# A change to a kernel

A Trainium2 kernel in raw Bass. Each change is traced through the code before it is run; then its result is given, and at the end why.

## The kernel

This version passes the check below. Lines that stand in the diff are not repeated here, as marked.

~~~python
import concourse.bass as bass
from concourse import mybir
from contextlib import ExitStack
# ... lines 4 to 14 stand in the diff
    f32 = mybir.dt.float32
    f32r = mybir.dt.float32r
    u8 = mybir.dt.uint8
    u32 = mybir.dt.uint32
    ALU = mybir.AluOpType
    ACT = mybir.ActivationFunctionType
    AX = mybir.AxisListType
# ... lines 22 to 42 stand in the diff
    def after(tile, n):
        return (tile[0], tile[1] + n)
    def exists(tile):
# ... lines 46 to 51 stand in the diff
            return stack.enter_context(nc.sbuf_tensor(name, shape, dt))
        def ps(name, shape):
# ... lines 54 to 82 stand in the diff
        iota8 = sb("iota8", [P, E])
        neg_half = sb("neg_half", [P, 1])
        stats1 = sb("stats1", [P, 12])
        mean_var1 = sb("mean_var1", [P, 2])
        var_eps1 = sb("var_eps1", [P, 1])
        rstd1 = sb("rstd1", [P, 1])
        stats2 = sb("stats2", [P, 12])
        mean_var2 = sb("mean_var2", [P, 2])
        var_eps2 = sb("var_eps2", [P, 1])
        rstd2 = sb("rstd2", [P, 1])
        s_part = sb("s_part", [P, M])
        s_all = sb("s_all", [P, M])
        neg_max = sb("neg_max", [P, 1])
        e_all = sb("e_all", [P, M])
        e_split = sb("e_split", [P, 2 * M], f32r)
        e_sum = sb("e_sum", [P, 1])
        e_inv = sb("e_inv", [P, 1])
        e_scale = sb("e_scale", [P, 1])
        eT = sb("eT", [P, P], f32r)
        top8 = sb("top8", [P, 8])
        top8_at = sb("top8_at", [P, 8], u32)
        top2_at = sb("top2_at", [P, 2])
        gate_num = sb("gate_num", [P, 2])
        gate_den = sb("gate_den", [P, 1])
        gate_inv = sb("gate_inv", [P, 1])
        gate = sb("gate", [P, 2])
        gate_a = sb("gate_a", [P, E])
        gate_b = sb("gate_b", [P, E])
        w_dense = sb("w_dense", [P, E])
# ... lines 112 to 141 stand in the diff
        ctx_split = sem("ctx_split")
# ... lines 143 to 152 stand in the diff
        e_split_done = sem("e_split_done")
        eT_done = sem("eT_done")
        eT_copied = sem("eT_copied")
        readout_done = sem("readout_done")
        x1_done = sem("x1_done")
        ln2_step = sem("ln2_step")
        rstd2_done = sem("rstd2_done")
        xn2_done = sem("xn2_done")
        x2T_done = sem("x2T_done")
        x2T_hi_done = sem("x2T_hi_done")
        x2T_split = sem("x2T_split")
        lr_done = sem("lr_done")
        router_step = sem("router_step")
        gate_exp_done = sem("gate_exp_done")
        h_done = sem("h_done")
        hT_done = sem("hT_done")
# ... lines 169 to 175 stand in the diff
        def _(sp):
# ... lines 177 to 202 stand in the diff
                if j == 0 and exists((b, TPB)):
                    sp.wait_ge(ctx_split, b + 1)
                    sp.wait_ge(mask_step, b * 3 + 3)
                    load_ctx(b + 1)
            with sp.Fori(0, NB - 1) as b:
                for j in range(TPB):
                    step((b, j))
            for j in range(TPB):
                step((NB - 1, j))
            for s in range(XS):
                sp.wait_ge(stored[s], 16 * NT // XS)
        @block.gpsimd
        def _(pool):
            pool.memset(ident[:, :], 0.0).then_inc(ident_zeroed, 1)
            pool.wait_ge(ident_zeroed, 1)
            pool.affine_select(out=ident[:, :], in_=ident[:, :], compare_op=ALU.not_equal, fill=1.0,
                               base=0, pattern=[[-1, P]], channel_multiplier=1).then_inc(constants_ready, 1)
            for e in range(E):
                pool.memset(iota8[:, e:e + 1], float(e)).then_inc(constants_ready, 1)
            pool.memset(gate_num[:, 0:1], 1.0).then_inc(constants_ready, 1)
            pool.memset(neg_half[:, :], -0.5).then_inc(constants_ready, 1)
            pool.wait_ge(constants_ready, E + 3)
            def rstd(tile, var_eps, out_, steps, done):
                pool.wait_ge(steps, count(tile, 4, 4))
                pool.tensor_tensor(out_[:, :], var_eps[:, :], neg_half[:, :], ALU.pow).then_inc(done, 1)
            def norm1(tile):
                rstd(tile, var_eps1, rstd1, ln1_step, rstd1_done)
            def norm2(tile):
                rstd(tile, var_eps2, rstd2, ln2_step, rstd2_done)
            def step(tile):
                if exists(after(tile, 2)):
                    norm1(after(tile, 2))
                if exists(after(tile, 1)):
                    norm2(after(tile, 1))
            norm1((0, 0))
            norm1((0, 1))
            norm2((0, 0))
            with pool.Fori(0, NB - 1) as b:
                for j in range(TPB):
                    step((b, j))
            for j in range(TPB):
                step((NB - 1, j))
# ... lines 245 to 263 stand in the diff
                act.wait_ge(x1_done, count(tile, 2))
                act.wait_ge(eT_done, count(tile, 1))
                act.activation(e_all[:, :], s_all[:, :], ACT.Exp, bias=neg_max[:, :],
                               accum_out=e_sum[:, :]).then_inc(exp_done, 1)
                act.activation(e_split[:, 0:M], s_all[:, :], ACT.Exp, bias=neg_max[:, :]).then_inc(exp_done, 1)
# ... lines 269 to 275 stand in the diff
                    act.copy(chunks(xT2_hi[:, tile[1] % 2], i), half(tp_ps, i)).then_inc(x2T_hi_done, 1)
            def gate_exp(tile):
                act.wait_ge(router_step, count(tile, 9, 1))
                act.activation(gate_num[:, 1:2], top8[:, 0:1], ACT.Exp, bias=top8[:, 1:2],
# ... lines 280 to 322 stand in the diff
            for j in range(TPB):
                step((NB - 1, j))
# ... lines 325 to 372 stand in the diff
                                  negate=True).then_inc(softmax_step, 1)
            def softmax_split(tile):
                dve.wait_ge(exp_done, count(tile, 2, 2))
                dve.tensor_tensor(e_split[:, M:2 * M], e_all[:, :], e_split[:, 0:M].bitcast(f32),
                                  ALU.subtract).then_inc(e_split_done, 1)
                dve.reciprocal(e_inv[:, :], e_sum[:, :]).then_inc(softmax_step, 1)
                dve.wait_ge(softmax_step, count(tile, 5, 4))
                dve.tensor_tensor(e_scale[:, :], e_inv[:, :], any_valid[:, :], ALU.mult).then_inc(softmax_step, 1)
            def add_readout(tile):
                dve.wait_ge(softmax_step, count(tile, 5, 5))
                for i in range(2):
                    xh = half(x[:, slot(tile), :], i)
                    dve.wait_ge(readout_done, count(tile, 2, i + 1))
                    dve.scalar_tensor_tensor(out=xh, in0=half(ro_ps, i), scalar=e_scale[:, :], in1=xh,
# ... lines 387 to 393 stand in the diff
                dve.tensor_scalar(xn2[:, :], x[:, slot(tile), :], mean_var2[:, 0:1], rstd2[:, :],
                                  ALU.subtract, ALU.mult).then_inc(xn2_done, 1)
            def x2T_low(tile):
                k = tile[1] % 2
                for i in range(2):
                    dve.wait_ge(x2T_hi_done, count(tile, 2, i + 1))
# ... lines 400 to 406 stand in the diff
                dve.wait_ge(router_step, count(tile, 9, 1))
                dve.sem_inc(waits_alone, 1)
                dve.max_index(top8_at[:, :], top8[:, :], logits).then_inc(router_step, 1)
                dve.wait_ge(router_step, count(tile, 9, 2))
                dve.tensor_copy(top2_at[:, :], top8_at[:, 0:2]).then_inc(router_step, 1)
            def router_gate(tile):
                dve.wait_ge(gate_exp_done, count(tile, 1, 1))
                dve.tensor_scalar_add(gate_den[:, :], gate_num[:, 1:2], 1.0).then_inc(router_step, 1)
                dve.wait_ge(router_step, count(tile, 9, 4))
                dve.reciprocal(gate_inv[:, :], gate_den[:, :]).then_inc(router_step, 1)
                dve.wait_ge(router_step, count(tile, 9, 5))
                dve.tensor_scalar(gate[:, :], gate_num[:, :], gate_inv[:, :], SCALING, ALU.mult, ALU.mult)\
                   .then_inc(router_step, 1)
                dve.wait_ge(router_step, count(tile, 9, 6))
                dve.tensor_scalar(gate_a[:, :], iota8[:, :], top2_at[:, 0:1], gate[:, 0:1], ALU.is_equal, ALU.mult)\
                   .then_inc(router_step, 1)
                dve.tensor_scalar(gate_b[:, :], iota8[:, :], top2_at[:, 1:2], gate[:, 1:2], ALU.is_equal, ALU.mult)\
                   .then_inc(router_step, 1)
                dve.wait_ge(router_step, count(tile, 9, 8))
                dve.tensor_tensor(w_dense[:, :], gate_a[:, :], gate_b[:, :], ALU.add).then_inc(router_step, 1)
                dve.wait_ge(router_step, count(tile, 9, 9))
                dve.tensor_tensor(h[:, :].rearrange("p (e r) -> p e r", r=R),
                                  lr_ps[:, 0:ER].rearrange("p (e r) -> p e r", r=R),
                                  w_dense[:, :].unsqueeze(2).to_broadcast([P, E, R]),
# ... lines 431 to 503 stand in the diff
            for j in range(TPB):
# ... lines 505 to 536 stand in the diff
                    pe.wait_ge(ctx_split, b + j // TPB + 1)
                pe.wait_ge(eT_copied, count(tile, 1, 1))
                for i in range(2):
                    pe.matmul(half(ro_ps, i), eT[:, :], half(ctx_hi, i), start=True, stop=False)
                    pe.matmul(half(ro_ps, i), eT[:, :], half(ctx_lo, i), start=False, stop=True)\
                      .then_inc(readout_done, 1)
            def x2_transposes(tile):
# ... lines 544 to 607 stand in the diff
                    step((b, j))
            for j in range(TPB):
                step((NB - 1, j))
def kernel(x, ctx_2048, mask_BxS2_bk0, L0_ffn_weight, L0_ffn_lora_A, L0_ffn_lora_B, L0_ffn_router_w):
    import numpy as np
    import concourse.bacc as bacc
    from concourse import mybir as mb
    from concourse.bass_utils import run_bass_kernel_spmd
    P = 128
    def by_contraction(a):
        n, d = a.shape
        return np.ascontiguousarray(a.T.reshape(d // P, P, n).transpose(1, 0, 2))
    x, ctx, mask = np.asarray(x), np.asarray(ctx_2048), np.asarray(mask_BxS2_bk0)
    weight, lora_a, lora_b, router = (
        np.asarray(a) for a in (L0_ffn_weight, L0_ffn_lora_A, L0_ffn_lora_B, L0_ffn_router_w))
# ... lines 623 to 635 stand in the diff
    args = [nc.dram_tensor(f"in_{n}", a.shape, mb.dt.from_np(a.dtype), kind="ExternalInput").ap()
            for n, a in arrays.items()]
    out = nc.dram_tensor("out", (B * S // P, P, O), mb.dt.float32, kind="ExternalOutput").ap()
    xattn_lora_moe_kernel(nc, *args, out)
    r = run_bass_kernel_spmd(nc, [{f"in_{n}": a for n, a in arrays.items()}], core_ids=[0])
    return r.results[0]["out"].reshape(B, S, O)
~~~

## The check

Each version is built for the chip and then run in the instruction-level simulator with its race detector on. The run must end, and the outputs must be finite and agree with the reference within bounds. A version can fail by a data race, a semaphore race, a deadlock, NaN or inf, wrong values, a read of memory that it has not written, or a refusal by the build. The simulator fills memory that was never written with NaN and refuses most reads of bytes that still belong to an earlier tile.

## Change 1, to the kernel above

~~~diff
--- before.py
+++ after.py
@@ -4,11 +4,10 @@
 def xattn_lora_moe_kernel(
     nc: bass.Bass,
     x_in: bass.AP,
+    xT_in: bass.AP,
     ctx_in: bass.AP,
-    ctxT_in: bass.AP,
     mask_in: bass.AP,
     wT_in: bass.AP,
-    lrT_in: bass.AP,
     bT_in: bass.AP,
     out: bass.AP,
 ):
@@ -22,21 +21,27 @@
     P = 128
     NT, _, D = x_in.shape
     NB, M, _ = ctx_in.shape
-    O = wT_in.shape[2]
-    LR = lrT_in.shape[2]
-    ER = bT_in.shape[0]
+    ER, O = bT_in.shape
+    WC = wT_in.shape[2]
+    LR = WC - O
     E = LR - ER
     R = ER // E
     C = D // P
     HC = C // 2
     H = 512
     TPB = NT // NB
+    T2 = 2 * P
     XS = 4
     EPS = 1e-5
     SCALING = 2.0
     SCALE = float(D) ** -0.5
     MASKED = 1e30
     assert D == 2 * H and O == 2 * H and M * 2 == P and ER == P and TPB % XS == 0
+    SIDE = WC // 6 * 2
+    W0 = O - 2 * SIDE
+    GROUPS = [(0, W0 + LR), (W0 + LR, SIDE), (W0 + LR + SIDE, SIDE)]
+    OUTS = [(0, W0), (W0, SIDE), (W0 + SIDE, SIDE)]
+    G = len(GROUPS)
     def count(tile, per, more=0):
         b, j = tile
         return b * (TPB * per) + (j * per + more)
@@ -46,6 +51,9 @@
         return not isinstance(tile[0], int) or tile[0] * TPB + tile[1] < NT
     def slot(tile):
         return tile[1] % XS
+    def pairs(tile, per, more=0):
+        b, j = tile
+        return b * (TPB // 2 * per) + (j // 2 * per + more)
     stack = ExitStack()
     with stack:
         def sb(name, shape, dt=f32):
@@ -54,29 +62,29 @@
             return stack.enter_context(nc.psum_tensor(name, shape, f32))
         def sem(name):
             return stack.enter_context(nc.semaphore(name))
-        w_hi = sb("w_hi", [P, C, O], f32r)
-        w_lo = sb("w_lo", [P, C, O], f32r)
-        lr_hi = sb("lr_hi", [P, C, LR], f32r)
-        lr_lo = sb("lr_lo", [P, C, LR], f32r)
+        w_hi = sb("w_hi", [P, C, WC], f32r)
+        w_lo = sb("w_lo", [P, C, WC], f32r)
         b_hi = sb("b_hi", [P, O], f32r)
         b_lo = sb("b_lo", [P, O], f32r)
-        w_raw = sb("w_raw", [P, 3, O])
-        lr_raw = sb("lr_raw", [P, C, LR])
+        w_raw = [sb(f"w_raw{i}", [P, C, GROUPS[0][1]]) for i in range(2)]
         b_raw = sb("b_raw", [P, O])
         ctxT = sb("ctxT", [P, C, 2 * M], f32r)
         ctx_hi = sb("ctx_hi", [P, D], f32r)
         ctx_lo = sb("ctx_lo", [P, D], f32r)
-        ctxT_raw = sb("ctxT_raw", [P, C, M])
         ctx_raw = sb("ctx_raw", [P, D])
+        ctx_centred = sb("ctx_centred", [P, D])
+        ctx_stats = sb("ctx_stats", [P, 12])
+        ctx_mean_var = sb("ctx_mean_var", [P, 2])
         mask_raw = sb("mask_raw", [P, M], u8)
         mask_f = sb("mask_f", [P, M])
         mask_bias = sb("mask_bias", [P, M])
         any_valid = sb("any_valid", [P, 1])
         x = sb("x", [P, XS, D])
-        xn1 = sb("xn1", [P, D])
         xn2 = sb("xn2", [P, D])
-        xT1_hi = sb("xT1_hi", [P, C, P], f32r)
-        xT1_lo = sb("xT1_lo", [P, C, P], f32r)
+        xT_raw = sb("xT_raw", [P, 2, C, T2])
+        xT_hi = sb("xT_hi", [P, C, T2], f32r)
+        xT_lo = sb("xT_lo", [P, C, T2], f32r)
+        sT = sb("sT", [P, T2])
         xT2_hi = sb("xT2_hi", [P, 2, C, P], f32r)
         xT2_lo = sb("xT2_lo", [P, 2, C, P], f32r)
         ident = sb("ident", [P, P])
@@ -112,30 +120,37 @@
         h = sb("h", [P, ER])
         hT_hi = sb("hT_hi", [P, P], f32r)
         hT_lo = sb("hT_lo", [P, P], f32r)
-        base_ps = ps("base_ps", [P, O])
-        lr_ps = ps("lr_ps", [P, H])
+        base_ps = [ps(f"base_ps{g}", [P, H]) for g in range(G)]
         s_ps = ps("s_ps", [P, H])
         ro_ps = ps("ro_ps", [P, D])
         tp_ps = ps("tp_ps", [P, D])
+        st_ps = ro_ps[:, 0:2 * M]
+        et_ps = ro_ps[:, H:H + P]
+        lr_ps = base_ps[0][:, W0:W0 + LR]
         def half(t, i):
             return t[:, i * H:(i + 1) * H]
         def chunks(t, i):
             return t[:, i * HC:(i + 1) * HC, :].rearrange("p c n -> p (c n)")
+        def both_rows(t, i):
+            return half(t, i).rearrange("p (c k m) -> p c k m", c=HC, k=2)[:, :, 0, :]
+        def w_columns(t, g):
+            c0, n = GROUPS[g]
+            return t[:, :, c0:c0 + n]
         x_loaded = [sem(f"x_loaded{s}") for s in range(XS)]
         stored = [sem(f"stored{s}") for s in range(XS)]
-        ctx_loaded = [sem(f"ctx_loaded{i}") for i in range(4)]
-        w_loaded = [sem(f"w_loaded{c}") for c in range(C)]
-        lr_loaded = sem("lr_loaded")
+        xT_loaded = [sem(f"xT_loaded{i}") for i in range(2)]
+        ctx_loaded = [sem(f"ctx_loaded{i}") for i in range(3)]
+        w_loaded = [sem(f"w_loaded{g}") for g in range(G)]
         b_loaded = sem("b_loaded")
         constants_ready = sem("constants_ready")
         ident_zeroed = sem("ident_zeroed")
         waits_alone = sem("waits_alone")
         w_hi_done = sem("w_hi_done")
         w_split = sem("w_split")
-        lr_hi_done = sem("lr_hi_done")
-        lr_split = sem("lr_split")
         b_hi_done = sem("b_hi_done")
         b_split = sem("b_split")
+        ctx_step = sem("ctx_step")
+        ctxT_done = sem("ctxT_done")
         ctxT_hi_done = sem("ctxT_hi_done")
         ctxT_split = sem("ctxT_split")
         ctx_hi_done = sem("ctx_hi_done")
@@ -143,10 +158,10 @@
         mask_step = sem("mask_step")
         ln1_step = sem("ln1_step")
         rstd1_done = sem("rstd1_done")
-        xn1_done = sem("xn1_done")
-        x1T_done = sem("x1T_done")
-        x1T_hi_done = sem("x1T_hi_done")
-        x1T_split = sem("x1T_split")
+        xT_hi_done = sem("xT_hi_done")
+        xT_split = sem("xT_split")
+        sT_done = sem("sT_done")
+        sT_copied = sem("sT_copied")
         scores_done = sem("scores_done")
         softmax_step = sem("softmax_step")
         exp_done = sem("exp_done")
@@ -169,7 +184,7 @@
         hT_hi_done = sem("hT_hi_done")
         hT_split = sem("hT_split")
         base_done = sem("base_done")
-        FREE = 2
+        FREE = G
         out_done = sem("out_done")
         block = stack.enter_context(nc.Block())
         @block.sync
@@ -177,26 +192,36 @@
             def load_x(tile):
                 b, j = tile
                 sp.dma_start(x[:, slot(tile), :], x_in[b * TPB + j]).then_inc(x_loaded[slot(tile)], 16)
+            def load_xT(tile):
+                b, j = tile
+                k = j // 2 % 2
+                sp.dma_start(xT_raw[:, k], xT_in[b * (TPB // 2) + j // 2]).then_inc(xT_loaded[k], 16)
             def load_ctx(b):
-                sp.dma_start(ctxT_raw[:, :, :], ctxT_in[b]).then_inc(ctx_loaded[0], 16)
-                sp.dma_start(ctx_raw[0:M, :], ctx_in[b]).then_inc(ctx_loaded[1], 16)
-                sp.dma_start(ctx_raw[M:P, :], ctx_in[b]).then_inc(ctx_loaded[2], 16)
-                sp.dma_start(mask_raw[:, :], mask_in[b].partition_broadcast(P)).then_inc(ctx_loaded[3], 16)
+                sp.dma_start(ctx_raw[0:M, :], ctx_in[b]).then_inc(ctx_loaded[0], 16)
+                sp.dma_start(ctx_raw[M:P, :], ctx_in[b]).then_inc(ctx_loaded[1], 16)
+                sp.dma_start(mask_raw[:, :], mask_in[b].partition_broadcast(P)).then_inc(ctx_loaded[2], 16)
+            def load_w(g):
+                c0, n = GROUPS[g]
+                sp.dma_start(w_raw[g % 2][:, :, 0:n], wT_in[:, :, c0:c0 + n]).then_inc(w_loaded[g], 16)
+            load_ctx(0)
+            load_xT((0, 0))
             load_x((0, 0))
-            load_ctx(0)
-            sp.dma_start(lr_raw[:, :, :], lrT_in).then_inc(lr_loaded, 16)
-            for c in range(C):
-                if c >= 3:
-                    sp.wait_ge(w_split, c - 2)
-                sp.dma_start(w_raw[:, c % 3, :], wT_in[:, c, :]).then_inc(w_loaded[c], 16)
-                if c == 2:
-                    sp.dma_start(b_raw[:, :], bT_in).then_inc(b_loaded, 16)
-                    for j in range(1, XS):
-                        load_x((0, j))
+            load_w(0)
+            load_w(1)
+            load_x((0, 1))
+            sp.dma_start(b_raw[:, :], bT_in).then_inc(b_loaded, 16)
+            sp.wait_ge(w_split, 1)
+            load_w(2)
+            load_xT((0, 2))
+            for j in range(2, XS):
+                load_x((0, j))
             def step(tile):
                 b, j = tile
-                sp.wait_ge(out_done, count(tile, 2, FREE + 2))
+                sp.wait_ge(out_done, count(tile, G, FREE + G))
                 sp.dma_start(out[b * TPB + j], x[:, slot(tile), :]).then_inc(stored[slot(tile)], 16)
+                if j % 2 == 0 and exists(after(tile, 4)):
+                    sp.wait_ge(xT_split, pairs(tile, 1, 2))
+                    load_xT(after(tile, 4))
                 if exists(after(tile, XS)):
                     sp.wait_ge(stored[slot(tile)], b * (16 * TPB // XS) + 16 * (j // XS + 1))
                     load_x(after(tile, XS))
@@ -245,19 +270,24 @@
         @block.scalar
         def _(act):
             def ctxT_high(b):
+                for i in range(2):
+                    act.wait_ge(ctxT_done, b * 2 + i + 1)
+                    act.copy(ctxT[:, i * HC:(i + 1) * HC, 0:M], both_rows(tp_ps, i)).then_inc(ctxT_hi_done, 1)
+            def ctx_high(b):
                 act.wait_ge(ctx_loaded[0], b * 16 + 16)
-                act.wait_ge(scores_done, count((b, 0), 1))
-                act.copy(ctxT[:, :, 0:M], ctxT_raw[:, :, :]).then_inc(ctxT_hi_done, 1)
-            def ctx_high(b):
                 act.wait_ge(ctx_loaded[1], b * 16 + 16)
-                act.wait_ge(ctx_loaded[2], b * 16 + 16)
                 act.wait_ge(readout_done, count((b, 0), 2))
                 act.copy(ctx_hi[:, :], ctx_raw[:, :]).then_inc(ctx_hi_done, 1)
-            def x1T_high(tile):
+            def xT_high(tile):
+                b, j = tile
+                k = j // 2 % 2
+                act.wait_ge(xT_loaded[k], b * (16 * TPB // 4) + 16 * (j // 4 + 1))
+                act.wait_ge(sT_done, pairs(tile, 1))
+                act.copy(xT_hi[:, :, :], xT_raw[:, k]).then_inc(xT_hi_done, 1)
+            def sT_copy(tile):
+                act.wait_ge(sT_done, pairs(tile, 1, 1))
                 act.wait_ge(scores_done, count(tile, 1))
-                for i in range(2):
-                    act.wait_ge(x1T_done, count(tile, 2, i + 1))
-                    act.copy(chunks(xT1_hi, i), half(ro_ps, i)).then_inc(x1T_hi_done, 1)
+                act.copy(sT[:, :], s_ps[:, 0:T2]).then_inc(sT_copied, 1)
             def softmax_exp(tile):
                 act.wait_ge(softmax_step, count(tile, 5, 3))
                 act.wait_ge(e_split_done, count(tile, 1))
@@ -269,7 +299,7 @@
             def eT_copy(tile):
                 act.wait_ge(eT_done, count(tile, 1, 1))
                 act.wait_ge(readout_done, count(tile, 2))
-                act.copy(eT[:, :], s_ps[:, 0:P]).then_inc(eT_copied, 1)
+                act.copy(eT[:, :], et_ps).then_inc(eT_copied, 1)
             def x2T_high(tile):
                 for i in range(2):
                     act.wait_ge(x2T_done, count(tile, 2, i + 1))
@@ -280,43 +310,43 @@
                                scale=-1.0).then_inc(gate_exp_done, 1)
             def hT_high(tile):
                 act.wait_ge(hT_done, count(tile, 1, 1))
-                act.copy(hT_hi[:, :], lr_ps[:, 0:P]).then_inc(hT_hi_done, 1)
-            def w_high(c):
-                act.wait_ge(w_loaded[c], 16)
-                act.copy(w_hi[:, c, :], w_raw[:, c % 3, :]).then_inc(w_hi_done, 1)
+                act.copy(hT_hi[:, :], s_ps[:, 0:P]).then_inc(hT_hi_done, 1)
+            def w_high(g):
+                n = GROUPS[g][1]
+                act.wait_ge(w_loaded[g], 16)
+                act.copy(w_columns(w_hi, g), w_raw[g % 2][:, :, 0:n]).then_inc(w_hi_done, 1)
             def step(tile):
                 b, j = tile
                 nxt, nxt2 = after(tile, 1), after(tile, 2)
+                if exists(nxt):
+                    softmax_exp(nxt)
+                if j % 2 == 0 and exists(nxt2):
+                    xT_high(nxt2)
+                if exists(nxt):
+                    eT_copy(nxt)
                 gate_exp(tile)
-                if exists(nxt):
-                    softmax_exp(nxt)
-                    eT_copy(nxt)
+                if j == TPB - 3 and exists((b, TPB)):
+                    ctxT_high(b + 1)
                 hT_high(tile)
-                if j == TPB - 2 and exists(nxt2):
-                    ctxT_high(b + 1)
+                if exists(nxt):
+                    x2T_high(nxt)
+                if j % 2 == 0 and exists(nxt2):
+                    sT_copy(nxt2)
+                if j == TPB - 2 and exists((b, TPB)):
                     ctx_high(b + 1)
-                if exists(nxt2):
-                    x1T_high(nxt2)
-                if exists(nxt):
-                    x2T_high(nxt)
             act.wait_ge(constants_ready, E + 3)
+            ctx_high(0)
+            xT_high((0, 0))
             ctxT_high(0)
-            x1T_high((0, 0))
-            ctx_high(0)
-            act.wait_ge(lr_loaded, 16)
-            act.copy(lr_hi[:, :, :], lr_raw[:, :, :]).then_inc(lr_hi_done, 1)
+            sT_copy((0, 0))
+            w_high(0)
             softmax_exp((0, 0))
-            w_high(0)
             eT_copy((0, 0))
             w_high(1)
-            w_high(2)
+            x2T_high((0, 0))
             act.wait_ge(b_loaded, 16)
             act.copy(b_hi[:, :], b_raw[:, :]).then_inc(b_hi_done, 1)
-            x1T_high((0, 1))
-            w_high(3)
-            x2T_high((0, 0))
-            for c in range(4, C):
-                w_high(c)
+            w_high(2)
             with act.Fori(0, NB - 1) as b:
                 for j in range(TPB):
                     step((b, j))
@@ -325,48 +355,56 @@
         @block.vector
         def _(dve):
             def mask(b):
-                dve.wait_ge(ctx_loaded[3], b * 16 + 16)
+                dve.wait_ge(ctx_loaded[2], b * 16 + 16)
                 dve.tensor_copy(mask_f[:, :], mask_raw[:, :]).then_inc(mask_step, 1)
                 dve.wait_ge(mask_step, b * 3 + 1)
                 dve.tensor_scalar(mask_bias[:, :], mask_f[:, :], -1.0, MASKED, ALU.add, ALU.mult)\
                    .then_inc(mask_step, 1)
                 dve.reduce_max(any_valid[:, :], mask_f[:, :], AX.X).then_inc(mask_step, 1)
+            def ctx_centre(b):
+                dve.wait_ge(ctx_loaded[0], b * 16 + 16)
+                dve.wait_ge(ctx_loaded[1], b * 16 + 16)
+                for i in range(2):
+                    dve.bn_stats(ctx_stats[:, 6 * i:6 * i + 6], half(ctx_raw, i)).then_inc(ctx_step, 1)
+                dve.wait_ge(ctx_step, b * 4 + 2)
+                dve.sem_inc(waits_alone, 1)
+                dve.bn_aggr(ctx_mean_var[:, :], ctx_stats[:, :]).then_inc(ctx_step, 1)
+                dve.wait_ge(ctx_step, b * 4 + 3)
+                dve.tensor_scalar(ctx_centred[:, :], ctx_raw[:, :], ctx_mean_var[:, 0:1], None, ALU.subtract)\
+                   .then_inc(ctx_step, 1)
             def ctxT_low(b):
-                dve.wait_ge(ctxT_hi_done, b + 1)
-                dve.tensor_tensor(ctxT[:, :, M:2 * M], ctxT_raw[:, :, :], ctxT[:, :, 0:M].bitcast(f32),
-                                  ALU.subtract).then_inc(ctxT_split, 1)
+                for i in range(2):
+                    c = slice(i * HC, (i + 1) * HC)
+                    dve.wait_ge(ctxT_hi_done, b * 2 + i + 1)
+                    dve.tensor_tensor(ctxT[:, c, M:2 * M], both_rows(tp_ps, i), ctxT[:, c, 0:M].bitcast(f32),
+                                      ALU.subtract).then_inc(ctxT_split, 1)
             def ctx_low(b):
                 dve.wait_ge(ctx_hi_done, b + 1)
                 dve.tensor_tensor(ctx_lo[:, :], ctx_raw[:, :], ctx_hi[:, :].bitcast(f32),
                                   ALU.subtract).then_inc(ctx_split, 1)
-            def norm_stats(tile, stats, mean_var, var_eps, steps):
+            def norm_stats(tile, stats, mean_var, var_eps, steps, times):
                 for i in range(2):
                     dve.bn_stats(stats[:, 6 * i:6 * i + 6], half(x[:, slot(tile), :], i)).then_inc(steps, 1)
                 dve.wait_ge(steps, count(tile, 4, 2))
                 dve.sem_inc(waits_alone, 1)
                 dve.bn_aggr(mean_var[:, :], stats[:, :]).then_inc(steps, 1)
                 dve.wait_ge(steps, count(tile, 4, 3))
-                dve.tensor_scalar_add(var_eps[:, :], mean_var[:, 1:2], EPS).then_inc(steps, 1)
+                dve.tensor_scalar(var_eps[:, :], mean_var[:, 1:2], EPS, times, ALU.add, ALU.mult).then_inc(steps, 1)
             def norm1_stats(tile):
                 b, j = tile
                 dve.wait_ge(x_loaded[slot(tile)], b * (16 * TPB // XS) + 16 * (j // XS + 1))
-                norm_stats(tile, stats1, mean_var1, var_eps1, ln1_step)
-            def norm1(tile):
+                norm_stats(tile, stats1, mean_var1, var_eps1, ln1_step, SCALE ** -2)
+            def xT_low(tile):
+                dve.wait_ge(xT_hi_done, pairs(tile, 1, 1))
+                dve.tensor_tensor(xT_lo[:, :, :], xT_raw[:, tile[1] // 2 % 2], xT_hi[:, :, :].bitcast(f32),
+                                  ALU.subtract).then_inc(xT_split, 1)
+            def softmax_scores(tile):
                 dve.wait_ge(rstd1_done, count(tile, 1, 1))
-                dve.wait_ge(x1T_done, count(tile, 2))
-                dve.tensor_scalar(xn1[:, :], x[:, slot(tile), :], mean_var1[:, 0:1], rstd1[:, :],
-                                  ALU.subtract, ALU.mult).then_inc(xn1_done, 1)
-            def x1T_low(tile):
-                for i in range(2):
-                    dve.wait_ge(x1T_hi_done, count(tile, 2, i + 1))
-                    dve.tensor_tensor(chunks(xT1_lo, i), half(ro_ps, i), chunks(xT1_hi, i).bitcast(f32),
-                                      ALU.subtract).then_inc(x1T_split, 1)
-            def softmax_scores(tile):
                 dve.wait_ge(scores_done, count(tile, 1, 1))
-                dve.scalar_tensor_tensor(out=s_part[:, :], in0=s_ps[:, M:2 * M], scalar=SCALE,
+                dve.scalar_tensor_tensor(out=s_part[:, :], in0=st_ps[:, M:2 * M], scalar=rstd1[:, :],
                                          in1=mask_bias[:, :], op0=ALU.mult, op1=ALU.add).then_inc(softmax_step, 1)
                 dve.wait_ge(softmax_step, count(tile, 5, 1))
-                dve.scalar_tensor_tensor(out=s_all[:, :], in0=s_ps[:, 0:M], scalar=SCALE,
+                dve.scalar_tensor_tensor(out=s_all[:, :], in0=st_ps[:, 0:M], scalar=rstd1[:, :],
                                          in1=s_part[:, :], op0=ALU.mult, op1=ALU.add).then_inc(softmax_step, 1)
                 dve.wait_ge(softmax_step, count(tile, 5, 2))
                 dve.tensor_reduce(out=neg_max[:, :], in_=s_all[:, :], axis=AX.X, op=ALU.max,
@@ -387,7 +425,7 @@
                                              op0=ALU.mult, op1=ALU.add).then_inc(x1_done, 1)
             def norm2_stats(tile):
                 dve.wait_ge(x1_done, count(tile, 2, 2))
-                norm_stats(tile, stats2, mean_var2, var_eps2, ln2_step)
+                norm_stats(tile, stats2, mean_var2, var_eps2, ln2_step, 1.0)
             def norm2(tile):
                 dve.wait_ge(rstd2_done, count(tile, 1, 1))
                 dve.wait_ge(x2T_done, count(tile, 2))
@@ -400,7 +438,7 @@
                     dve.tensor_tensor(chunks(xT2_lo[:, k], i), half(tp_ps, i), chunks(xT2_hi[:, k], i).bitcast(f32),
                                       ALU.subtract).then_inc(x2T_split, 1)
             def router_top(tile):
-                logits = lr_ps[:, ER:ER + E]
+                logits = lr_ps[:, ER:LR]
                 dve.wait_ge(lr_done, count(tile, 1, 1))
                 dve.sem_inc(waits_alone, 1)
                 dve.max(top8[:, :], logits).then_inc(router_step, 1)
@@ -431,73 +469,67 @@
                                   ALU.mult).then_inc(h_done, 1)
             def hT_low(tile):
                 dve.wait_ge(hT_hi_done, count(tile, 1, 1))
-                dve.tensor_tensor(hT_lo[:, :], lr_ps[:, 0:P], hT_hi[:, :].bitcast(f32),
+                dve.tensor_tensor(hT_lo[:, :], s_ps[:, 0:P], hT_hi[:, :].bitcast(f32),
                                   ALU.subtract).then_inc(hT_split, 1)
-            def add_base(tile):
-                for i in range(2):
-                    xh = half(x[:, slot(tile), :], i)
-                    dve.wait_ge(base_done, count(tile, 2, i + 1))
-                    dve.tensor_tensor(xh, half(base_ps, i), xh, ALU.add).then_inc(out_done, 1)
-            def w_low(c):
-                dve.wait_ge(w_hi_done, c + 1)
-                dve.tensor_tensor(w_lo[:, c, :], w_raw[:, c % 3, :], w_hi[:, c, :].bitcast(f32),
-                                  ALU.subtract).then_inc(w_split, 1)
+            def add_base(tile, g):
+                o0, n = OUTS[g]
+                xg = x[:, slot(tile), o0:o0 + n]
+                dve.wait_ge(base_done, count(tile, G, g + 1))
+                dve.tensor_tensor(xg, base_ps[g][:, 0:n], xg, ALU.add).then_inc(out_done, 1)
+            def w_low(g):
+                dve.wait_ge(w_hi_done, g + 1)
+                dve.tensor_tensor(w_columns(w_lo, g), w_raw[g % 2][:, :, 0:GROUPS[g][1]],
+                                  w_columns(w_hi, g).bitcast(f32), ALU.subtract).then_inc(w_split, 1)
             def step(tile):
                 b, j = tile
                 nxt, nxt2 = after(tile, 1), after(tile, 2)
-                router_top(tile)
                 if exists(nxt):
                     softmax_scores(nxt)
-                router_gate(tile)
-                if exists(nxt):
                     softmax_split(nxt)
                 if exists(nxt2):
                     norm1_stats(nxt2)
-                    norm1(nxt2)
+                if j % 2 == 0 and exists(nxt2):
+                    xT_low(nxt2)
+                router_top(tile)
+                router_gate(tile)
+                if j == TPB - 3 and exists((b, TPB)):
+                    ctxT_low(b + 1)
                 if exists(nxt):
                     add_readout(nxt)
                     norm2_stats(nxt)
                 hT_low(tile)
                 if exists(nxt):
                     norm2(nxt)
-                if exists(nxt2):
-                    x1T_low(nxt2)
+                if j == TPB - 4 and exists((b, TPB)):
+                    ctx_centre(b + 1)
                 if exists(nxt):
                     x2T_low(nxt)
-                if j == TPB - 2 and exists(nxt2):
-                    ctxT_low(b + 1)
+                if j == TPB - 2 and exists((b, TPB)):
                     ctx_low(b + 1)
                     mask(b + 1)
-                add_base(tile)
+                for g in range(G):
+                    add_base(tile, g)
             dve.sem_inc(out_done, FREE)
             dve.wait_ge(constants_ready, E + 3)
+            ctx_centre(0)
+            mask(0)
+            ctx_low(0)
+            xT_low((0, 0))
+            ctxT_low(0)
             norm1_stats((0, 0))
-            norm1((0, 0))
-            ctxT_low(0)
-            mask(0)
-            x1T_low((0, 0))
-            ctx_low(0)
             dve.wait_ge(mask_step, 3)
             softmax_scores((0, 0))
-            dve.wait_ge(lr_hi_done, 1)
-            dve.tensor_tensor(lr_lo[:, :, :], lr_raw[:, :, :], lr_hi[:, :, :].bitcast(f32),
-                              ALU.subtract).then_inc(lr_split, 1)
             softmax_split((0, 0))
             w_low(0)
-            w_low(1)
+            norm1_stats((0, 1))
             add_readout((0, 0))
             norm2_stats((0, 0))
-            norm1_stats((0, 1))
             norm2((0, 0))
-            norm1((0, 1))
-            w_low(2)
+            w_low(1)
+            x2T_low((0, 0))
             dve.wait_ge(b_hi_done, 1)
             dve.tensor_tensor(b_lo[:, :], b_raw[:, :], b_hi[:, :].bitcast(f32), ALU.subtract).then_inc(b_split, 1)
-            x1T_low((0, 1))
-            w_low(3)
-            x2T_low((0, 0))
-            for c in range(4, C):
-                w_low(c)
+            w_low(2)
             with dve.Fori(0, NB - 1) as b:
                 for j in range(TPB):
                     step((b, j))
@@ -505,32 +537,35 @@
                 step((NB - 1, j))
         @block.tensor
         def _(pe):
-            def three(out_, a_hi, a_lo, w_h, w_l, start, stop):
-                pe.matmul(out_, a_hi, w_h, start=start, stop=False)
-                pe.matmul(out_, a_hi, w_l, start=False, stop=False)
-                return pe.matmul(out_, a_lo, w_h, start=False, stop=stop)
+            def three(out_, a_hi, a_lo, w_h, w_l, start, stop, again=False):
+                pe.matmul(out_, a_hi, w_h, start=start, stop=False, skip_group_check=again)
+                pe.matmul(out_, a_hi, w_l, start=False, stop=False, skip_group_check=again)
+                return pe.matmul(out_, a_lo, w_h, start=False, stop=stop, skip_group_check=again)
             def transposes(ps_, src, done):
                 for c in range(C):
                     mm = pe.transpose(ps_[:, c * P:(c + 1) * P], src[:, c * P:(c + 1) * P], ident[:, :])
                     if c % HC == HC - 1:
                         mm.then_inc(done, 1)
-            def x1_transposes(tile):
-                pe.wait_ge(xn1_done, count(tile, 1, 1))
+            def ctx_transposes(b):
+                pe.wait_ge(ctx_step, b * 4 + 4)
+                transposes(tp_ps, ctx_centred, ctxT_done)
+            def pair_scores(tile):
+                b, j = tile
+                if j % TPB == 0:
+                    pe.wait_ge(ctxT_split, b * 2 + (j // TPB * 2 + 2))
+                pe.wait_ge(xT_split, pairs(tile, 1, 1))
+                for c in range(C):
+                    pe.matmul(s_ps[:, 0:T2], ctxT[:, c, :], xT_hi[:, c, :], start=(c == 0), stop=False)
+                    mm = pe.matmul(s_ps[:, 0:T2], ctxT[:, c, :], xT_lo[:, c, :], start=False, stop=(c == C - 1))
+                mm.then_inc(sT_done, 1)
+            def scores(tile):
+                k = tile[1] % 2
+                pe.wait_ge(sT_copied, pairs(tile, 1, 1))
                 pe.wait_ge(x1_done, count(tile, 2))
-                transposes(ro_ps, xn1, x1T_done)
-            def scores(tile):
-                b, j = tile
-                if j % TPB == 0:
-                    pe.wait_ge(ctxT_split, b + j // TPB + 1)
-                pe.wait_ge(x1T_split, count(tile, 2, 2))
-                pe.wait_ge(eT_copied, count(tile, 1))
-                for c in range(C):
-                    pe.matmul(s_ps[:, 0:2 * M], xT1_hi[:, c, :], ctxT[:, c, :], start=(c == 0), stop=False)
-                    mm = pe.matmul(s_ps[:, 0:2 * M], xT1_lo[:, c, :], ctxT[:, c, :], start=False, stop=(c == C - 1))
-                mm.then_inc(scores_done, 1)
+                pe.transpose(st_ps, sT[:, k * P:(k + 1) * P], ident[:, :]).then_inc(scores_done, 1)
             def e_transpose(tile):
                 pe.wait_ge(e_split_done, count(tile, 1, 1))
-                pe.transpose(s_ps[:, 0:P], e_split[:, :].bitcast(f32), ident[:, :]).then_inc(eT_done, 1)
+                pe.transpose(et_ps, e_split[:, :].bitcast(f32), ident[:, :]).then_inc(eT_done, 1)
             def readout(tile):
                 b, j = tile
                 if j % TPB == 0:
@@ -544,64 +579,62 @@
                 pe.wait_ge(xn2_done, count(tile, 1, 1))
                 pe.wait_ge(x2T_split, count(tile, 2))
                 transposes(tp_ps, xn2, x2T_done)
-            def lora_first(tile):
+            def base(tile, g, chunks_):
                 k = tile[1] % 2
-                if tile[1] == 0:
-                    pe.wait_ge(lr_split, 1)
-                pe.wait_ge(x2T_split, count(tile, 2, 2))
-                for c in range(C):
-                    mm = three(lr_ps[:, 0:LR], xT2_hi[:, k, c, :], xT2_lo[:, k, c, :],
-                               lr_hi[:, c, :], lr_lo[:, c, :], c == 0, c == C - 1)
-                mm.then_inc(lr_done, 1)
-            def base(tile, c):
-                k = tile[1] % 2
-                if tile[1] == 0:
-                    pe.wait_ge(w_split, c + 1)
-                if c == 0:
-                    pe.wait_ge(out_done, count(tile, 2, FREE))
-                for a, w in ((xT2_hi, w_hi), (xT2_hi, w_lo), (xT2_lo, w_hi)):
-                    for i in range(2):
-                        pe.matmul(half(base_ps, i), a[:, k, c, :], half(w[:, c, :], i),
-                                  start=(c == 0 and a is xT2_hi and w is w_hi), stop=False)
+                ps_ = base_ps[g][:, 0:GROUPS[g][1]]
+                if chunks_[0] == 0:
+                    if tile[1] == 0:
+                        pe.wait_ge(w_split, g + 1)
+                    pe.wait_ge(out_done, count(tile, G, g + 1))
+                for c in chunks_:
+                    mm = three(ps_, xT2_hi[:, k, c, :], xT2_lo[:, k, c, :], w_columns(w_hi, g)[:, c, :],
+                               w_columns(w_lo, g)[:, c, :], c == 0, g == 0 and c == C - 1)
+                if g == 0 and c == C - 1:
+                    mm.then_inc(lr_done, 1)
             def h_transpose(tile):
                 pe.wait_ge(h_done, count(tile, 1, 1))
-                pe.transpose(lr_ps[:, 0:P], h[:, :], ident[:, :]).then_inc(hT_done, 1)
-            def lora_second(tile):
+                pe.transpose(s_ps[:, 0:P], h[:, :], ident[:, :]).then_inc(hT_done, 1)
+            def lora_second(tile, g):
+                o0, n = OUTS[g]
                 if tile[1] == 0:
                     pe.wait_ge(b_split, 1)
                 pe.wait_ge(hT_split, count(tile, 1, 1))
-                for i in range(2):
-                    three(half(base_ps, i), hT_hi[:, :], hT_lo[:, :], half(b_hi, i), half(b_lo, i), False, True)\
-                        .then_inc(base_done, 1)
+                three(base_ps[g][:, 0:n], hT_hi[:, :], hT_lo[:, :], b_hi[:, o0:o0 + n], b_lo[:, o0:o0 + n],
+                      False, True, again=(g == 0)).then_inc(base_done, 1)
             def step(tile):
+                b, j = tile
                 nxt, nxt2 = after(tile, 1), after(tile, 2)
-                lora_first(tile)
                 if exists(nxt):
                     scores(nxt)
-                base(tile, 0)
-                base(tile, 1)
+                pe.wait_ge(x2T_split, count(tile, 2, 2))
+                base(tile, 0, range(C))
                 if exists(nxt):
                     e_transpose(nxt)
-                base(tile, 2)
+                base(tile, 1, range(3))
+                if j == TPB - 3 and exists((b, TPB)):
+                    ctx_transposes(b + 1)
                 if exists(nxt):
                     readout(nxt)
+                base(tile, 1, range(3, C))
+                base(tile, 2, range(4))
                 h_transpose(tile)
-                base(tile, 3)
-                base(tile, 4)
-                base(tile, 5)
-                if exists(nxt2):
-                    x1_transposes(nxt2)
-                base(tile, 6)
-                if exists(nxt):
+                if exists(nxt):
+                    if j == TPB - 3 and exists((b, TPB)):
+                        pe.wait_ge(ctxT_split, b * 2 + 4)
                     x2_transposes(nxt)
-                base(tile, 7)
-                lora_second(tile)
+                lora_second(tile, 0)
+                lora_second(tile, 1)
+                if j % 2 == 0 and exists(nxt2):
+                    pair_scores(nxt2)
+                base(tile, 2, range(4, C))
+                lora_second(tile, 2)
             pe.wait_ge(constants_ready, E + 3)
-            x1_transposes((0, 0))
+            ctx_transposes(0)
+            pair_scores((0, 0))
             scores((0, 0))
             e_transpose((0, 0))
             readout((0, 0))
-            x1_transposes((0, 1))
+            pe.wait_ge(ctxT_split, 2)
             x2_transposes((0, 0))
             with pe.Fori(0, NB - 1) as b:
                 for j in range(TPB):
@@ -623,13 +656,13 @@
     B, S, D = x.shape
     E, R, _ = lora_a.shape
     O = weight.shape[0]
+    w0 = O - 2 * ((O + E * R + E) // 6 * 2)
     arrays = {
         "x": np.ascontiguousarray(x.reshape(B * S // P, P, D)),
+        "xT": np.stack([by_contraction(rows) for rows in x.reshape(B * S // (2 * P), 2 * P, D)]),
         "ctx": np.ascontiguousarray(ctx),
-        "ctxT": np.stack([by_contraction(c) for c in ctx]),
         "mask": np.ascontiguousarray(mask),
-        "wT": by_contraction(weight),
-        "lrT": by_contraction(np.concatenate([lora_a.reshape(E * R, D), router], axis=0)),
+        "wT": by_contraction(np.concatenate([weight[:w0], lora_a.reshape(E * R, D), router, weight[w0:]])),
         "bT": np.ascontiguousarray(lora_b.transpose(0, 2, 1).reshape(E * R, O)),
     }
     nc = bacc.Bacc("TRN2", target_bir_lowering=False, num_devices=1)
~~~

### Trace

1. Hunks in order.
- Arguments: `xT_in` is added; `ctxT_in` and `lrT_in` go.
- Shapes: `ER, O = bT_in.shape`, plus `WC`, `GROUPS`, `OUTS` and `G`=3.
- SBUF: `w_hi`/`w_lo` become [P,C,WC], `w_raw` becomes two buffers, and `xT_*`, `sT`, `ctx_centred` are new.
- PSUM: three `base_ps`, with `st_ps` and `et_ps` inside `ro_ps` and `lr_ps` inside `base_ps[0]`.
- Semaphores: `xT_*`, `sT_*`, `ctx_step`, `ctxT_done` are new; the `lr_*` split and `x1T_*` go.
- SP, ACT, DVE and PE bodies are reordered, and the host arrays are rebuilt.

2. Shapes. D=O=1024, ER=128, C=8, M=64. With E=8, LR=136 and WC=1160. SIDE=1160//6*2=386, W0=1024-772=252. GROUPS are (0,388), (388,386), (774,386), ending at 1160. OUTS are 252, 386, 386, summing to 1024. The host's `w0` is 1024-2*386=252, and its columns are weight[:252], lora, router, weight[252:]. Group 1 starts at 388, which is weight 252. Consistent, and every width is at most 512.

3. Space. PSUM: base 3 banks, `s_ps` 1, `ro_ps` 2, `tp_ps` 2, total 8, which fits. SBUF bytes per partition: `w_hi`+`w_lo` 74240; b_hi, b_lo, b_raw 12288; w_raw 2×12416=24832; ctxT 4096; ctx_hi, lo, raw, centred 16384; x 16384; xn2 4096; xT_raw 16384; xT_hi and xT_lo 16384; sT 1024; xT2 pair 16384. The sum is 202496. Then ident 512, h, hT_hi and hT_lo 1536, e_split 512, eT 512, mask_raw 64, mask_f, mask_bias, s_part, s_all, e_all 5×256=1280, and smalls: stats 3×48, iota8, gates and w_dense 4×32, top8 pair 64, about 100 for the rest. That adds about 4850, giving about 207350. The limit is near 208 KiB = 212992, so about 5.6 KB remains. It fits, per the SBUF page's usable figure.

4. Algebra. Scores are x·(ctx - mean)·rstd1. Since centred context sums to zero along D, the mean of x drops out. `var_eps1` is (var+eps)·SCALE^-2, so pow(-0.5) gives SCALE·rstd. Right. The readout uses raw ctx. Right. ctx rows are duplicated in partitions 0–63 and 64–127, so the transpose gives [d, 128] per chunk and `both_rows` takes k=0: 4 chunks×64. `half` 512 = c 4 × k 2 × m 64. The ACT output `ctxT[:, 4 chunks, 0:M]` is [P,4,64]; shapes match.

5. Pair scores. Output is `s_ps[:,0:256]`: partitions = 2M=128 rows (hi 64, low 64), columns 256 tokens. Transposing each 128 columns gives [token, 128], where columns 0:64 are hi and 64:128 low. `softmax_scores` adds both. Correct. xT in is [P,C,256] from `by_contraction`. pairs index b·(TPB//2)+j//2 matches if TPB is even; TPB%4==0 is asserted.

6. Does `s_ps` order hold? Its users on PE are pair_scores, then h_transpose. In the loop at j even: h_transpose(tile) writes s_ps[0:128]; ACT hT_high and DVE hT_low read; lora_second waits `hT_split` ≥ j+1; then pair_scores writes s_ps. Ordered. Next h_transpose(tile j+1) must follow sT_copy(nxt2). PE `scores(nxt)` waits `sT_copied`: in step j+1, scores(j+2) waits pairs(j+2)+1, which is sT_copied of that pair, before h_transpose(j+1). Ordered. For the prologue, pair_scores((0,0)) then scores((0,0)) waits sT_copied ≥1. At odd j there is no pair_scores, and h_transpose(j+1) follows lora_second's hT_split(j). Good.

7. `ro_ps` bank 0 holds `st_ps`, bank 1 `et_ps`. scores(t) waits x1_done ≥ 2t, so add_readout(t-1) has finished with both banks. readout(t) writes bank 0: DVE softmax reads of st_ps precede e_split, which e_transpose waited for, then eT_copied. Softmax_split waits exp_done, which waits softmax_step 3. Bank 1: eT_copied is waited. ACT `softmax_exp` reads no PSUM. Readout starts with start=True in each bank. Good.

8. `tp_ps`. ctx_transposes(b+1) at PE step j=TPB-3 writes tp_ps before x2_transposes(nxt). Prior users: x2T_high and low of tile j; PE had waited x2T_split(j) 2 at step start. ctx reads by ACT ctxT_high and DVE ctxT_low; PE waits ctxT_split b·2+4 before x2_transposes. ACT and DVE in the same bank: low i waits hi i+1, while ACT does half 1, a different bank. Fine. Prologue waits ctxT_split ≥2. `ctxT` overwrite: pair_scores for the last pair of block b (TPB-2, TPB-1) runs in PE step j=TPB-4. ctxT_high waits ctxT_done, incremented by a PE transpose at step TPB-3, later in PE order and completing in order. Good. Next pair_scores of block b+1 runs at j=TPB-2, with nxt2=(b,TPB): j%TPB==0, waits ctxT_split b·2+(2+2). Good.

9. Context loads. SP load_ctx(b+1) at step j=0 waits ctx_split b+1 and mask_step. Must also follow the ctx_centre(b) read of ctx_raw: DVE order with ctx_split after; ctx_low waits nothing on it. In the prologue ctx_centre(0) precedes ctx_low on DVE and its ctx_step waits cover bn_stats, but the tensor_scalar increments ctx_step to 4 without a DVE wait. DVE completes in FIFO order, and in the loop ctx_centre runs at TPB-4, two steps before. ctx_high copies read ctx_raw, waited by ctx_hi_done. mask_bias: mask(b+1) is at j=TPB-2 after softmax_scores(b, TPB-1), since nxt=TPB-1. But `any_valid` is read by softmax_split(nxt) in the same step, before. Good. DVE ctx_centre at TPB-4 needs ctx_loaded from SP step 0; for TPB=4, DVE step 0 runs ctx_centre before its add_base(0), while SP step 0 waits `out_done` count+G+3, namely all three of DVE step 0's add_base, before load_ctx.

10. Question: does that deadlock? It depends on TPB. With TPB=4, DVE step 0 would wait ctx_loaded 32 that SP issues only after out_done 6, which needs DVE's own later instructions. With TPB≥8 ctx_centre is at step 4 or later, after. The inputs' S is not printed; the name carries "r2" and "seqx", and the host code gives TPB = S/128. XS=4 and `TPB % XS == 0` allow either. ctx is "2048" by name, while M=64 rows is the context length, so 2048 is likely a width label, not D. The old code placed ctx use at TPB-2, where TPB=4 works.

11. Correction on D. D == 2·H asserts D=1024 regardless, so "2048" names neither D nor M. A 16-tile sequence (S=2048) is then plausible, giving TPB=16. The printed lines do not settle it.

12. `base_ps` sharing. Bank 0: base(0) start clears the bank and sums 388 columns with stop at c=7; then lr_ps is read and `lora_second(0)` accumulates into 0:252 with start=False, has_written bits still set. DVE router reads lr_ps up to h; PE waits h_done and hT_split before writing again. out_done for g: waits count+g+1, with FREE=3; at tile 0, values 1,2,3 are met; at tile t, out_done ≥ 3t+g+1 means add_base(t-1,g), as total is 3+3(t-1)+g+1. Right. `h` and lr_ps reads precede the next start. `base(1)` split over range(3) and range(3,8): start only at c==0. lora_second(2) after base(2) c=7. Good.

13. PE/DVE/ACT cycle in a step. DVE: softmax_scores(nxt) needs PE scores(nxt), which needs sT_copied, by ACT at the end of step j-1. ACT order: softmax_exp, xT_high, eT_copy, gate_exp, ctxT_high, hT_high, x2T_high, sT_copy, ctx_high. sT_copy(nxt2) waits PE pair_scores, which waits xT_split, by DVE xT_low early. xT_high waits sT_done pairs (previous). PE lora_second needs hT_split: DVE hT_low after add_readout and norm2_stats, which need PE readout, earlier. x2_transposes needs xn2 by DVE norm2, after hT_low, which needs hT_high and PE h_transpose, before. Pool: norm1(after 2) then norm2(after 1); DVE norm1_stats precedes. rstd1 is overwritten by pool for nxt2 only after ln1_step, which follows softmax_scores(nxt) on DVE. Closed.

14. XT loads and epilogue. load_xT(after 4) at even j waits xT_split j//2+2, the pair j+2; slot k of j+4 equals that of j, whose split precedes. w_raw slot 0 is reloaded after w_split 1. Prologue: DVE w_low(0) precedes add_readout; PE base(0) waits. SP waits w_split 1 before load_xT((0,2)), with x tiles 0 and 1 loaded. No cycle. x slots: stored waits hold.

15. Engine rules. scalar_tensor_tensor has one PSUM input (st_ps); in1 is SBUF. ACT copy outputs f32r SBUF, except `sT`, which is f32. The f32 transposes use ident and sT as plain f32. GpSimd is not given PSUM. `skip_group_check` covers the reopened group in bank 0.

16. Weighing. The one open place is ctx_centre at TPB-4, safe when TPB exceeds 4. The riskiest new sharing is `s_ps` between pair_scores and h_transpose, closed by `pe.wait_ge(sT_copied, pairs(tile, 1, 1))`. The forecast is a pass.

Verdict before the run: it passes the check (chance of passing: 77 in 100).

### Result

The version failed with a data race.

~~~text
RaceCondition: Single-core race (core 0)
READ(mask_bias) without proper synchronization with prior op WRITE(mask_bias) which is DVE instruction #279, but this READ is only synchronized with DVE instructions through #278.
Prior Instruction I-1782 : DVE TensorScalarPtr wait:S[mask_step]>=R[DVE_tmp_1779] out=[dt.float32@mask_bias_set:[[64, 128], [1, 64]]] in=[dt.float32@mask_f_set:[[64, 128], [1, 64]], -1, 1000000000000000000000000000000] op0=AluOpType.add reverse0=False op1=AluOpType.mult reverse1=False apply_transpose=False is_tensor_scalar_addr=False is_scalar_tensor_tensor=False is_tensor_tensor_scan=False negate_second_output=False  update:S[mask_step]++1
Current Instruction I-1800 : DVE TensorScalarPtr wait:S[scores_done]>=R[DVE_tmp_1796] out=[dt.float32@s_part_set:[[64, 128], [1, 64]]] in=[dt.float32@ro_ps_set+64:[[1024, 128], [1, 64]], dt.float32@rstd1_set:[[1, 128], [1, 1]], dt.float32@mask_bias_set:[[64, 128], [1, 64]]] op0=AluOpType.mult reverse0=False op1=AluOpType.add reverse1=False apply_transpose=False is_tensor_scalar_addr=False is_scalar_tensor_tensor=True is_tensor_tensor_scan=False negate_second_output=False  update:S[softmax_step]++1
~~~

## Trying a fix

The message says that DVE #279, the `tensor_scalar` of `mask` that writes `mask_bias`, is not known complete when `softmax_scores` reads it; DVE is synchronized only through #278. `mask(b + 1)` runs near the end of the step `j == TPB - 2`. After it come only `add_base` waits on PE. The change moved `softmax_scores(nxt)` ahead of `router_top(tile)` in the DVE `step`, so the next step reads the new mask before any `router_step` wait on a later DVE increment, which had covered the write. The prologue has its own `dve.wait_ge(mask_step, 3)`; the loop has none. A repair can wait for the block's three increments, `3b + 6` for tile `(b, TPB)`. Placing it in `softmax_scores` covers every first tile and keeps the new order.

~~~diff
--- before.py
+++ after.py
@@ -400,4 +400,7 @@
                                   ALU.subtract).then_inc(xT_split, 1)
             def softmax_scores(tile):
+                b, j = tile
+                if j % TPB == 0:
+                    dve.wait_ge(mask_step, b * 3 + (j // TPB * 3 + 3))
                 dve.wait_ge(rstd1_done, count(tile, 1, 1))
                 dve.wait_ge(scores_done, count(tile, 1, 1))
~~~

At a block's first tile the read now follows all three increments of `mask_step`, so both `mask_bias` and `any_valid` are complete. `mask(b + 1)` stands earlier in DVE order and raises the count to exactly `3b + 6`, so no deadlock arises; the prologue's count is 3 as before. The remaining risk is a second fault at the block crossing that this race hid, in the shared `ro_ps`, `s_ps` or context buffers. Their waits recount cleanly, so a pass is likely. Chance of passing: 87 in 100.

The patched version passed the check.

The pass confirms that the missing wait was the fault and that no second fault hid behind it; the patched version was not run on a chip. The patch cures it with one wait per block. It gives up no part of the change. The prologue's `dve.wait_ge(mask_step, 3)` now repeats the new wait. "the loop has none" is loose: `mask` waits in the loop too, but for `b * 3 + 1`. The end of `mask` would also do.

## Why change 1 failed

The rule comes from the message: DVE program order alone does not order a write and a later read. Before the change, the wait in `router_top` on DVE's own `max`, issued after `mask`, covered these lines. On a chip, the VectorE page of the Trainium skill measured that one intervening DVE op removes the stale read. Here `reduce_max` and three adds intervene, so likely only the checker objects (not run).

The trace in hindsight. Step 9 reached the place and tested half of it: "mask_bias: mask(b+1) is at j=TPB-2 after softmax_scores(b, TPB-1)". With DVE's own `softmax_step` waits in between, that closes write after read. The read after write, one step later in the same trip, was never posed. No step asked what the move of `router_top` took away, though the diff shows both lines. The surviving prologue line `dve.wait_ge(mask_step, 3)` also showed that this read needs a wait.

Step 9's "DVE completes in FIFO order" is no fault where it is used: a wait on a later DVE op also covers the earlier ones. It does not order a later op that has no such wait, and the VectorE page warns that the pipeline drain does not make a same-engine read after write safe.

Step 10's hang is conditional on TPB = 4. The patched version has the same `ctx_centre` and `load_ctx` placement and passed, so that case does not arise in the check. Step 16's "The one open place is ctx_centre at TPB-4" was therefore false: the open place was the read of `mask_bias`. Step 3's sum of 202496 bytes recounts correctly.

To carry over. When a change reorders calls on one engine, list for each moved self-wait which earlier writes it covered by accident, and test both directions of every buffer rewritten once per block, both within a trip and across trips.
